# A change to a kernel

A Trainium2 kernel in raw Bass. Each change is traced through the code before it is run; then its result is given, and at the end why.

## The inputs

From the reference program:

~~~python
kernel_name = 'mk_adj_ffn_d1_adj_r2_a2bb0b'
_drawn_inputs = setup_inputs
def setup_inputs(seed: int=0):
    np.random.seed(seed)
    _w = jnp.asarray
    def _rec_inputs():
        import jax
        import jax.numpy as jnp
        _gk = jax.random.key(seed)
        x = -0.0002928 + 1 * jax.random.normal(jax.random.fold_in(_gk, 1), (2048, 256), jnp.float32)
        _w = (1.0 + jnp.arange(2048, dtype=jnp.float32)) ** (-0.5)
        _w = _w / _w.mean()
        _pij = jnp.clip(0.00195312 * _w[:, None] * _w[None, :], 0.0, 1.0)
        _a = jax.random.uniform(jax.random.fold_in(_gk, 2), (2048, 2048)) < _pij
        _a = jnp.logical_or(_a, jnp.eye(2048, dtype=bool))
        _af = _a.astype(jnp.float32)
        _af = _af * jax.random.uniform(jax.random.fold_in(_gk, 3), (2048, 2048), jnp.float32, 0.05, 1)
        adj = _af
        return (x, adj)
    x, adj = _rec_inputs()
    def _L0_gnn_setup():
        import jax, jax.numpy as jnp
        import numpy as np
        N = 4096
        DIN = 256
        DOUT = 256
        key = jax.random.key(seed)
        k1, k2, k3 = jax.random.split(key, 3)
        x = jax.random.normal(k1, (N, DIN), dtype=jnp.float32)
        adj = jax.random.uniform(k2, (N, N), dtype=jnp.float32)
        W = jax.random.normal(k3, (DIN, DOUT), dtype=jnp.float32) * (1.0 / np.sqrt(DIN))
        b = jnp.zeros((DOUT,), dtype=jnp.float32)
        return {'x': x, 'adj': adj, 'W': W, 'b': b}
    _L0_gnn_all = _L0_gnn_setup()
    _L0_gnn_in = {k: v for k, v in _L0_gnn_all.items() if k in ('W', 'b')}
    del _L0_gnn_all
    def _L0_ffn_setup():
        import jax, jax.numpy as jnp
        import numpy as np
        TOP_K = 2
        key = jax.random.key(seed)
        ks = jax.random.split(key, 4)
        B, S, D, H, E = (2, 2048, 256, 1024, 8)
        scale_in = 1.0 / np.sqrt(D)
        scale_h = 1.0 / np.sqrt(H)
        return {'x': jax.random.normal(ks[0], (B, S, D), dtype=jnp.float32), 'gate_w': jax.random.normal(ks[1], (D, E), dtype=jnp.float32) * scale_in, 'gate_b': jnp.zeros((E,), dtype=jnp.float32), 'w1': jax.random.normal(ks[2], (E, D, H), dtype=jnp.float32) * scale_in, 'b1': jnp.zeros((E, H), dtype=jnp.float32), 'w2': jax.random.normal(ks[3], (E, H, D), dtype=jnp.float32) * scale_h, 'b2': jnp.zeros((E, D), dtype=jnp.float32)}
    _L0_ffn_all = _L0_ffn_setup()
    _L0_ffn_in = {k: v for k, v in _L0_ffn_all.items() if k in ('gate_w', 'gate_b', 'w1', 'b1', 'w2', 'b2')}
    del _L0_ffn_all
    return {'x': x, 'adj': adj, 'L0_gnn_W': _L0_gnn_in['W'], 'L0_gnn_b': _L0_gnn_in['b'], 'L0_ffn_gate_w': _L0_ffn_in['gate_w'], 'L0_ffn_gate_b': _L0_ffn_in['gate_b'], 'L0_ffn_w1': _L0_ffn_in['w1'], 'L0_ffn_b1': _L0_ffn_in['b1'], 'L0_ffn_w2': _L0_ffn_in['w2'], 'L0_ffn_b2': _L0_ffn_in['b2']}
def setup_inputs(seed=0):
    import zlib
    import numpy as np
    out = dict(_drawn_inputs(seed))
    spreads = {'L0_gnn_b': (0.0, 0.1),
     'L0_ffn_gate_b': (0.0, 0.1),
     'L0_ffn_b1': (0.0, 0.296),
     'L0_ffn_b2': (0.0, 0.1)}
    factors = {}
    for name, (base, spread) in spreads.items():
        noise = np.random.default_rng([zlib.crc32(name.encode()), seed]).standard_normal(out[name].shape)
        drawn = base * np.exp(spread * noise) if base else spread * noise
        out[name] = jnp.asarray(drawn.astype(out[name].dtype))
    for name, factor in factors.items():
        out[name] = (out[name] * factor).astype(out[name].dtype)
    return out
~~~

## The kernel

This version passes the check below. Parts that the changes do not touch are left out, as marked.

~~~python
from contextlib import ExitStack
import concourse.bass as bass
from concourse import mybir
F32, F16, BF16 = mybir.dt.float32, mybir.dt.float16, mybir.dt.bfloat16
I32, U32 = mybir.dt.int32, mybir.dt.uint32
ACT, ALU, AX = mybir.ActivationFunctionType, mybir.AluOpType, mybir.AxisListType
P = 128
N, D, H, E, TOPK = 2048, 256, 1024, 8, 2
T = N // P
KD = D // P
HT = H // P
NT = TOPK * T + E - 1
REGION = N + P
EMPTY = E * REGION
ROW = D + E + 1
GATE0, IDCOL = D, D + E
EPS = 1e-5
XSCALE = 2.0 ** 11
EXPO_UNIT = 1 << 23
U = 4
EARLY = 4
ORDER = [0, 4, 1, 5, 2, 6, 3, 7, 8, 9, 10, 11, 12, 13, 14, 15]
BANKS = [0, 4, 0, 4, 1, 4, 1, 4, 0, 1, 4, 0, 1, 4, 0, 1]
HALF = [0, 0, 1, 0, 0, 0, 1, 0, 0, 0, 0, 0, 0, 0, 0, 0]
PREP = [0, 2, 1, 3, 4, 5, 6, 7]
RB = 3
LOOPS = NT // U
WCOLS = KD * H
def build(nc, t):
    ctx = ExitStack()
    with ctx:
        def sb(name, shape, dt=F32):
            return ctx.enter_context(nc.sbuf_tensor(name, shape, dt))
        def sem(name):
            return ctx.enter_context(nc.semaphore(name))
        arena = sb("arena", [P, T * N])
        x_all = sb("x_all", [P, T, D])
        Y = sb("Y", [P, T, D])
        stage = sb("stage", [P, 2, WCOLS])
        b2r = sb("b2r", [P, E, D])
        gnnb = sb("gnnb", [P, D])
        W = sb("W", [P, KD, D])
        gw = sb("gw", [P, KD, E])
        gb = sb("gb", [P, E])
        b1 = sb("b1", [P, E, HT])
        xn = sb("xn", [P, 2, D])
        xnT = sb("xnT", [P, 2, D])
        x1 = sb("x1", [P, 2, D])
        row = sb("row", [P, RB, ROW])
        red = sb("red", [P, 2, P])
        scratch = sb("scratch", [P, WCOLS // 2])
# ... lines 52 to 56 left out
        before = sb("before", [P, P], BF16)
        iota8 = sb("iota8", [P, E])
        eoff = sb("eoff", [P, E])
        tokid = sb("tokid", [P, T])
        iotat = sb("iotat", [P, NT])
        stats = sb("stats", [P, T, 6])
        mv = sb("mv", [P, T, 2])
        veps = sb("veps", [P, T])
        rstd = sb("rstd", [P, T])
# ... lines 66 to 89 left out
        ss = sb("ss", [P, E, 3])
# ... lines 91 to 94 left out
        sc = sb("sc", [P, E, 3], I32)
# ... lines 96 to 104 left out
        PS = ctx.enter_context(nc.psum_tensor("PS", [P, 8, 512], F32))
        halfwords = arena[:, :].bitcast(F16).rearrange("p (e w n) -> p e w n", e=E, w=2)
        w1v = halfwords[:, :, 0, :]
        w2v = halfwords[:, :, 1, :]
        def region(s):
            return PS[:, BANKS[s], HALF[s] * D:(HALF[s] + 1) * D]
        def turned(b):
            return PS[:, 2 + b, 0:D]
        def psum_Y(b):
            return PS[:, 4 + b, 0:D]
        def psum_sum(i):
            return PS[:, 6 + i % 2, 0:1]
        psum_norm, psum_rank = PS[:, 5, 0:3], PS[:, 7, 0:E]
        psum_logits, psum_count = PS[:, 6, 0:E], PS[:, 6, E:2 * E]
        def psum_h(h):
            return PS[:, h // 2, (h % 2) * P:(h % 2 + 1) * P]
        junk = scratch[:, :].bitcast(BF16)
        cmp = scratch[0:1, 0:2 * E * NT].rearrange("p (q e t) -> p q e t", q=2, e=E)
        xflat = x_all[:, :, :].rearrange("p t d -> p (t d)")
        yflat = Y[:, :, :].rearrange("p t d -> p (t d)")
        g = xflat[:, 0:2 * H].rearrange("p (b n) -> p b n", b=2)
        hs = xflat[:, 2 * H:4 * H].bitcast(F16).rearrange("p (b q n) -> p b q n", b=2, q=2)
# ... lines 127 to 131 left out
        lin = W[:, 0, :]
        tt = lin[0:1, 0:6 * NT].rearrange("p (q t) -> p q t", q=6)
        xs = nc.dram_tensor("xs", (EMPTY + P, ROW), F32).ap()
        out = t["out"]
        x_in, small_in, late_in = [sem("x_in0"), sem("x_in1")], sem("small_in"), sem("late_in")
        adj_in = [sem(f"adj_in{i}") for i in range(T)]
        w_in = [sem("w1_in"), sem("w2_in")]
        const_chain, consts = sem("const_chain"), sem("consts")
        dve_chain = sem("dve_chain")
        veps_ready, rstd_ready = sem("veps_ready"), sem("rstd_ready")
        xn_ready, xnT_psum, xnT_ready = sem("xn_ready"), sem("xnT_psum"), sem("xnT_ready")
        Y_psum, Y_ready = sem("Y_psum"), sem("Y_ready")
        red_ready, rowsum_ready = sem("red_ready"), sem("rowsum_ready")
        deg_ready, deg_pow, dinv_ready = sem("deg_ready"), sem("deg_pow"), sem("dinv_ready")
        agg_ready, lin_done, x1_ready, x1_stored = (
            sem("agg_ready"), sem("lin_done"), sem("x1_ready"), [sem("x1_stored0"), sem("x1_stored1")])
        veps2_ready, rstd2_ready = sem("veps2_ready"), sem("rstd2_ready")
        logits_psum, logits_read = sem("logits_psum"), sem("logits_read")
        cum_ready, rank_psum, rank_read = sem("cum_ready"), sem("rank_psum"), sem("rank_read")
        negm_ready, exp_ready = sem("negm_ready"), sem("exp_ready")
        row_hi, slot_ready, scattered = sem("row_hi"), sem("slot_ready"), sem("scattered")
        squares, norm_psum, norm_sum = sem("squares"), sem("norm_psum"), sem("norm_sum")
        scale_ready, hi_ready, lo_ready = sem("scale_ready"), sem("hi_ready"), sem("lo_ready")
        count_psum, tables, pads_in = sem("count_psum"), sem("tables"), sem("pads_in")
# ... lines 156 to 178 left out
            return u, j
        @block.sync
        def _(sp):
            for c in range(2):
                sp.dma_start(x_all[:, c * T // 2:(c + 1) * T // 2, :],
                             t["x"][:, c * T // 2:(c + 1) * T // 2, :]).then_inc(x_in[c], 16)
            for i in range(T):
                sp.dma_start(arena[:, i * N:(i + 1) * N], t["adjT"][i]).then_inc(adj_in[i], 16)
            sp.wait_ge(consts, 1)
            sp.dma_start(xs[EMPTY:EMPTY + P, :], pad[:, :]).then_inc(pads_in, 16)
            sp.dma_start(out[N:N + P, :], pad[:, 0:D]).then_inc(pads_in, 16)
            def load_expert(n):
                for q, src in enumerate(("w1", "w2")):
                    if n:
                        sp.wait_ge(lo_ready, 2 * n - 1 + q)
                    sp.dma_start(stage[:, q, :], t[src][PREP[n]]).then_inc(w_in[q], 16)
            load_expert(0)
            for s in range(T):
                sp.wait_ge(x1_ready, s + 1)
                i = ORDER[s]
                sp.dma_start(out[i * P:(i + 1) * P, :], x1[:, s % 2, :])\
                  .then_inc(x1_stored[s % 2], 16)
                if s % 2 == 0 and 2 <= s:
                    load_expert(s // 2)
            sp.wait_ge(tables, 1)
            for e in range(E):
                r = sp.value_load(ptab[0:1, e:e + 1], min_val=0, max_val=EMPTY - P)
                sp.dma_start(xs[bass.ds(r, P), :], pad[:, :]).then_inc(pads_in, 16)
            sp.wait_ge(pads_in, 16 * (E + 2))
            sp.wait_ge(scattered, 16 * TOPK * T)
            sp.wait_ge(agg_ready, T)
            def load_rows(u, j):
                if not (isinstance(u, int) and u == 0):
                    sp.wait_ge(added, (u - 1) * U * 16 + (j + 1) * 16)
                r = sp.value_load(rtab[0:1, bass.ds(u * U + j, 1)], min_val=0, max_val=EMPTY)
                sp.dma_start(xrow[:, j, :], xs[bass.ds(r, P), :]).then_inc(xrow_in[j], 16)
            tiles(load_rows)(sp)
        @block.gpsimd
        def _(pool):
            n = [0]
            def link(ins):
                n[0] += 1
                ins.then_inc(const_chain, 1)
                pool.wait_ge(const_chain, n[0])
            pool.memset(identf[:, :], 0.0)
            pool.memset(identh[:, :], 0.0)
# ... lines 225 to 241 left out
            iota(iotat[:, :], [[1, NT]], 0, 0)
            iota(pad[:, IDCOL:IDCOL + 1], [[0, 1]], N, 1).then_inc(consts, 1)
            def power(o, v):
                return pool.tensor_tensor(o, v, halves[:, 0:v.shape[1]], ALU.pow)
            pool.wait_ge(consts, 1)
            pool.wait_ge(veps_ready, 1)
            power(rstd[:, :], veps[:, :]).then_inc(rstd_ready, 1)
            for i in range(T):
                pool.wait_ge(deg_ready, i + 1)
                power(dpow[:, i:i + 1], dmax[:, i:i + 1]).then_inc(deg_pow, 1)
            for s in range(T + 2):
                if s < T:
                    pool.wait_ge(veps2_ready, s + 1)
                    power(rstd2[:, s % 2, :], veps2[:, s % 2, :]).then_inc(rstd2_ready, 1)
                if s >= 2:
                    pool.wait_ge(slot_ready, s - 1)
                    b = (s - 2) % RB
                    for k in range(TOPK):
                        pool.indirect_dma_start(
                            xs[:, :], bass.IndirectOffsetOnAxis(ap=slot[:, b, k:k + 1], axis=0),
                            row[:, b, :], None).then_inc(scattered, 16)
            for b in range(2):
                pool.wait_ge(x1_stored[b], 16 * T // 2)
            pool.wait_ge(pads_in, 16 * (E + 2))
            def add_rows(u, j):
                first = isinstance(u, int) and u == 0 and j == 0
                if not first:
                    pool.wait_ge(added, (u * U + j) * 16)
                    pool.sem_inc(pool_step, 1)
                pool.wait_ge(y_ready, u * U + j + 1)
                pool.sem_inc(pool_step, 1)
                pool.indirect_dma_start(
                    out[:, :], bass.IndirectOffsetOnAxis(ap=idu[:, j, :], axis=0),
                    yout[:, j % 2, :], None, compute_op=ALU.add).then_inc(added, 16)
            tiles(add_rows)(pool)
            pool.wait_ge(added, 16 * NT)
        @block.scalar
        def _(act):
            for dst, src in ((W, "W"), (gw, "gate_w"), (b1, "b1")):
                act.dma_start(dst[:, :, :], t[src]).then_inc(small_in, 16)
            for dst, src in ((gb, "gate_b"), (gnnb, "gnn_b")):
                act.dma_start(dst[:, :], t[src]).then_inc(small_in, 16)
            def copy_xnT(n):
                act.wait_ge(xnT_psum, n + 1)
                if n >= 2:
                    if n - 2 < T:
                        act.wait_ge(Y_psum, n - 1)
                    else:
                        act.wait_ge(logits_psum, n - T - 1)
                act.activation(xnT[:, n % 2, :], turned(n % 2), ACT.Copy).then_inc(xnT_ready, 1)
            def copy_Y(i):
                act.wait_ge(Y_psum, i + 1)
                act.wait_ge(dinv_ready, i + 1)
                act.activation(Y[:, i, :], psum_Y(i % 2), ACT.Copy, scale=dinv[:, i:i + 1])\
                   .then_inc(Y_ready, 1)
            for i in range(T + 2):
                if i < T:
                    copy_xnT(i)
                if i >= 2:
                    copy_Y(i - 2)
                if i == T // 2:
                    act.dma_start(b2r[:, :, :], t["b2"]).then_inc(late_in, 16)
            def square_sums(n):
                if n == 0:
                    act.wait_ge(small_in, 16 * 5)
                for q in range(2):
                    act.wait_ge(w_in[q], 16 * (n + 1))
                    if n or q:
                        act.wait_ge(squares, 3 * n + q)
                    act.activation(junk, stage[:, q, :], ACT.Square,
                                   accum_out=ss[:, n, q:q + 1]).then_inc(squares, 1)
                act.wait_ge(squares, 3 * n + 2)
                act.activation(junk[:, 0:HT], b1[:, PREP[n], :], ACT.Square,
                               accum_out=ss[:, n, 2:3]).then_inc(squares, 1)
            def hi_parts(n, need):
                e = PREP[n]
                act.wait_ge(scale_ready, n + 1)
                act.wait_ge(agg_ready, need)
                act.activation(w1v[:, e, 0:WCOLS], stage[:, 0, :], ACT.Copy,
                               scale=sc[:, e, 0:1].bitcast(F32)).then_inc(hi_ready, 1)
                act.activation(w2v[:, e, :].rearrange("p (h q d) -> p h q d", q=2, d=D)[:, :, 0, :],
                               stage[:, 1, :].rearrange("p (h d) -> p h d", d=D), ACT.Copy,
                               scale=sc[:, e, 1:2].bitcast(F32)).then_inc(hi_ready, 1)
            square_sums(0)
            for s in range(T + 2):
                if 1 <= s <= T:
                    copy_xnT(T + s - 1)
                    b = (s - 1) % 2
                    act.wait_ge(negm_ready, s)
                    act.activation(ex[:, b, :], lg[:, b, :], ACT.Exp, bias=negm[:, b, :],
                                   accum_out=sumex[:, b, :]).then_inc(exp_ready, 1)
                if s % 2 == 0 and s >= 2:
                    hi_parts(s // 2 - 1, min(s + 1, T))
                if s % 2 and 3 <= s < T:
                    square_sums(s // 2)
            def copy_xT(u, j):
                act.wait_ge(xT_psum, u * U + j + 1)
                act.sem_inc(act_step, 1)
                if not (isinstance(u, int) and u * U + j < 2):
                    act.wait_ge(h_psum, HT // 2 * (u * U + j - 1))
                    act.sem_inc(act_step, 1)
                act.activation(xT[:, j % 2, :], PS[:, 6 + j % 2, 0:D].bitcast(F16), ACT.Copy)\
                   .then_inc(xT_ready, 1)
            def gelus(u, j, rows=None):
                tau = u * U + j
                e = act.value_load(etab[0:1, bass.ds(tau, 1)], min_val=0, max_val=E - 1)
                for h in range(HT):
                    if h % 2 == 0:
                        act.wait_ge(h_psum, HT // 2 * tau + h // 2 + 1)
                        act.sem_inc(act_step, 1)
                    if h == 0 and not (isinstance(u, int) and tau < 2):
# ... lines 353 to 370 left out
        def _(dve):
            n = [0]
            def link(ins):
                n[0] += 1
                ins.then_inc(dve_chain, 1)
                dve.wait_ge(dve_chain, n[0])
            for i in range(T):
                if i % (T // 2) == 0:
                    dve.wait_ge(x_in[i // (T // 2)], 16)
                last = dve.bn_stats(stats[:, i, :], x_all[:, i, :])
            link(last)
            for i in range(T):
                last = dve.bn_aggr(mv[:, i, :], stats[:, i, :])
            link(last)
            dve.tensor_scalar(veps[:, :], mv[:, :, 1], EPS, None, ALU.add).then_inc(veps_ready, 1)
            dve.wait_ge(rstd_ready, 1)
            def degree(i):
                dve.wait_ge(rowsum_ready, i + 1)
                dve.tensor_copy(deg[:, i:i + 1], psum_sum(i))
                dve.tensor_scalar(dmax[:, i:i + 1], psum_sum(i), 2.0 ** -126, None,
                                  ALU.max).then_inc(deg_ready, 1)
            def inverse_root(i):
                dve.wait_ge(deg_pow, i + 1)
                dve.scalar_tensor_tensor(dinv[:, i:i + 1], deg[:, i:i + 1], 0.0,
                                         dpow[:, i:i + 1], ALU.is_gt, ALU.mult)\
                   .then_inc(dinv_ready, 1)
            for i in range(T + 2):
                if i < T:
                    if i >= 2:
                        dve.wait_ge(xnT_psum, i - 1)
                    dve.tensor_scalar(xn[:, i % 2, :], x_all[:, i, :], mv[:, i, 0:1],
                                      rstd[:, i:i + 1], ALU.subtract, ALU.mult)\
                       .then_inc(xn_ready, 1)
                    dve.wait_ge(adj_in[i], 16)
                    if i >= 2:
                        dve.wait_ge(rowsum_ready, i - 1)
                    dve.tensor_reduce(
                        red[:, i % 2, :],
                        arena[:, i * N:(i + 1) * N].rearrange("p (k c) -> p c k", k=T),
                        AX.X, ALU.add).then_inc(red_ready, 1)
                if 1 <= i <= T:
                    degree(i - 1)
                if i >= 2:
                    inverse_root(i - 2)
            dve.wait_ge(small_in, 16 * 5)
            def new_x(s):
                i, b = ORDER[s], s % 2
                dve.wait_ge(agg_ready, s + 1)
                if s == 0:
                    dve.wait_ge(dinv_ready, T)
                dve.scalar_tensor_tensor(lin, region(s), dinv[:, i:i + 1], gnnb[:, :],
                                         ALU.mult, ALU.add).then_inc(lin_done, 1)
                dve.wait_ge(lin_done, s + 1)
                if s >= 2:
                    dve.wait_ge(x1_stored[b], 16 * (s // 2))
                dve.scalar_tensor_tensor(x1[:, b, :], lin, 0.0, x_all[:, i, :],
                                         ALU.max, ALU.add).then_inc(x1_ready, 1)
                dve.wait_ge(x1_ready, s + 1)
                link(dve.bn_stats(stats2[:, b, :], x1[:, b, :]))
                link(dve.bn_aggr(mv2[:, b, :], stats2[:, b, :]))
                dve.tensor_scalar(veps2[:, b, :], mv2[:, b, 1:2], EPS, None, ALU.add)\
                   .then_inc(veps2_ready, 1)
            def normalise(s):
                b = s % 2
                dve.wait_ge(rstd2_ready, s + 1)
                dve.wait_ge(xnT_psum, T + s - 1)
                dve.tensor_scalar(xn[:, b, :], x1[:, b, :], mv2[:, b, 0:1], rstd2[:, b, :],
                                  ALU.subtract, ALU.mult).then_inc(xn_ready, 1)
                dve.wait_ge(xn_ready, T + s + 1)
                if s >= RB:
                    dve.wait_ge(scattered, 16 * TOPK * (s - RB + 1))
                words = row[:, s % RB, 0:D].bitcast(F16)
                dve.tensor_scalar(words[:, 0:D], xn[:, b, :], XSCALE, None, ALU.mult)\
                   .then_inc(row_hi, 1)
                dve.wait_ge(row_hi, s + 1)
                dve.scalar_tensor_tensor(words[:, D:2 * D], xn[:, b, :], XSCALE, words[:, 0:D],
                                         ALU.mult, ALU.subtract)
                dve.tensor_copy(row[:, s % RB, IDCOL:IDCOL + 1], tokid[:, ORDER[s]:ORDER[s] + 1])
            def choose(s):
                b = s % 2
                dve.wait_ge(logits_psum, s + 1)
                dve.tensor_tensor(lg[:, b, :], psum_logits, gb[:, :], ALU.add)\
                   .then_inc(logits_read, 1)
                dve.wait_ge(logits_read, s + 1)
                link(dve.max(top8[:, b, :], lg[:, b, :]))
                dve.tensor_scalar(negm[:, b, :], top8[:, b, 0:1], -1.0, None, ALU.mult)\
                   .then_inc(negm_ready, 1)
                link(dve.max_index(idx8[:, :], top8[:, b, :], lg[:, b, :]))
                link(dve.tensor_copy(idxf[:, :], idx8[:, 0:TOPK]))
                for k in range(TOPK):
                    last = dve.tensor_scalar(oh[:, b, k, :], iota8[:, :], idxf[:, k:k + 1], None,
                                             ALU.is_equal)
                link(last)
                link(dve.tensor_tensor(mask[:, b, :], oh[:, b, 0, :], oh[:, b, 1, :], ALU.add))
                dve.tensor_tensor(cum[:, s + 1, :], cum[:, s, :], mask[:, b, :], ALU.add)\
                   .then_inc(cum_ready, 1)
            def gates(s):
                b = s % 2
                dve.wait_ge(exp_ready, s + 1)
                link(dve.reciprocal(rsum[:, b, :], sumex[:, b, :]))
                dve.scalar_tensor_tensor(row[:, s % RB, GATE0:GATE0 + E], ex[:, b, :],
                                         rsum[:, b, :], mask[:, b, :], ALU.mult, ALU.mult)
            def slots(s):
                b = s % 2
                dve.wait_ge(rank_psum, s + 1)
                dve.tensor_tensor(base[:, :], psum_rank, eoff[:, :], ALU.add)\
                   .then_inc(rank_read, 1)
                dve.wait_ge(rank_read, s + 1)
                for k in range(TOPK):
                    last = dve.tensor_tensor_reduce(tmp8[:, k, :], oh[:, b, k, :], base[:, :],
                                                    1.0, 0.0, ALU.mult, ALU.add, slotf[:, k:k + 1])
                link(last)
                dve.tensor_copy(slot[:, s % RB, :], slotf[:, :]).then_inc(slot_ready, 1)
            def scales(n):
                e = PREP[n]
                dve.wait_ge(norm_psum, n + 1)
                link(dve.tensor_scalar(ntmp[:, :], psum_norm[:, 2:3], 2.0, None, ALU.mult))
                dve.tensor_copy(nsum[:, 0:2], psum_norm[:, 0:2])
                dve.scalar_tensor_tensor(nsum[:, 2:3], psum_norm[:, 0:1], 2.0 * D, ntmp[:, :],
                                         ALU.mult, ALU.add).then_inc(norm_sum, 1)
                dve.wait_ge(norm_sum, n + 1)
                link(dve.tensor_scalar(mexp[:, :], nsum[:, :].bitcast(I32), 24, None,
                                       ALU.logical_shift_right))
                dve.tensor_scalar(sc[:, e, :], mexp[:, :], -float(EXPO_UNIT),
                                  204.0 * EXPO_UNIT, ALU.mult, ALU.add).then_inc(scale_ready, 1)
                link(dve.tensor_scalar(inv[:, :], mexp[:, :], float(EXPO_UNIT),
                                       50.0 * EXPO_UNIT, ALU.mult, ALU.add))
                invf = inv[:, :].bitcast(F32)
                dve.tensor_scalar(inv1[:, e:e + 1], invf[:, 0:1], 1.0 / XSCALE, None, ALU.mult)
                dve.tensor_tensor(inv2[:, e:e + 1], invf[:, 1:2], invf[:, 2:3], ALU.mult)
            def lo_parts(n):
                e = PREP[n]
                w2 = w2v[:, e, :].rearrange("p (h q d) -> p h q d", q=2, d=D)
                outs = w1v[:, e, WCOLS:2 * WCOLS], w2[:, :, 1, :]
                his = w1v[:, e, 0:WCOLS], w2[:, :, 0, :]
                src = stage[:, 0, :], stage[:, 1, :].rearrange("p (h d) -> p h d", d=D)
                for q in range(2):
                    dve.wait_ge(hi_ready, 2 * n + q + 1)
                    dve.scalar_tensor_tensor(outs[q], src[q], sc[:, e, q:q + 1].bitcast(F32),
                                             his[q], ALU.mult, ALU.subtract).then_inc(lo_ready, 1)
            for s in range(T + 2):
                if s < T:
                    new_x(s)
                if 1 <= s <= T:
                    choose(s - 1)
                if s % 2 == 0 and s >= 2:
                    scales(s // 2 - 1)
                if s < T:
                    normalise(s)
                if 1 <= s <= T:
                    gates(s - 1)
                if s >= 2:
                    slots(s - 2)
                if s % 2 == 0 and s >= 2:
                    lo_parts(s // 2 - 1)
            dve.wait_ge(count_psum, 1)
            dve.tensor_scalar(tli[:, 0, :], psum_count, float(P - 1), None, ALU.add)
            link(dve.tensor_tensor(ptab[0:1, :], psum_count[0:1, :], eoff[0:1, :], ALU.add))
# ... lines 529 to 547 left out
            dve.tensor_scalar(etab[:, :], tt[:, 0, :], float(E - 1), None, ALU.min)
            dve.tensor_scalar(rtab[:, :], tt[:, 4, :], float(EMPTY), None, ALU.min)\
               .then_inc(tables, 1)
            dve.wait_ge(tables, 1)
            def split(u, j, halves_):
                tau = u * U + j
                e = dve.value_load(etab[0:1, bass.ds(tau, 1)], min_val=0, max_val=E - 1)
                s = sc[:, :, :].bitcast(F32)[:, bass.ds(e, 1), 2:3].rearrange("p a b -> p (a b)")
                half = H // 2
                for q in halves_:
                    cols = slice(q * half, (q + 1) * half)
                    dve.wait_ge(g_ready, HT * tau + (q + 1) * HT // 2)
                    dve.sem_inc(dve_step, 1)
                    if q == 0 and not (isinstance(u, int) and tau < 2):
                        dve.wait_ge(y_psum, tau - 1)
                        dve.sem_inc(dve_step, 1)
                    dve.tensor_scalar(hs[:, j % 2, 0, cols], g[:, j % 2, cols], s, None,
                                      ALU.mult).then_inc(h_hi, 1)
                    dve.wait_ge(h_hi, 2 * tau + q + 1)
                    dve.sem_inc(dve_step, 1)
                    dve.scalar_tensor_tensor(hs[:, j % 2, 1, cols], g[:, j % 2, cols], s,
                                             hs[:, j % 2, 0, cols], ALU.mult, ALU.subtract)\
                       .then_inc(h_split, 1)
# ... lines 571 to 609 left out
        def _(pe):
# ... lines 611 to 626 left out
            def rowsum(i):
                pe.wait_ge(red_ready, i + 1)
                if i >= 2:
                    pe.wait_ge(deg_ready, i - 1)
                pe.matmul(psum_sum(i), red[:, i % 2, :], onesf[:, 0:1], start=True,
                          stop=True).then_inc(rowsum_ready, 1)
            half = T // 2
            def adj_product(s, ks, first=False):
                i, r = ORDER[s], region(s)
                before_it = [p for p in range(s) if BANKS[p] == BANKS[s]]
                if before_it and not first:
                    pe.wait_ge(lin_done, before_it[-1] + 1)
                for k in ks:
                    if s == 0 or first:
                        pe.wait_ge(Y_ready, k + 1)
                    c = i * N + k * P
                    last = pe.matmul(r, arena[:, c:c + P], Y[:, k, :],
                                     start=(k == 0 and not (i < EARLY and i % 2)),
                                     stop=(k == T - 1), skip_group_check=True)
                if ks[-1] == T - 1:
                    last.then_inc(agg_ready, 1)
            def logits(s):
                pe.wait_ge(xnT_ready, T + s + 1)
                if s:
                    pe.wait_ge(logits_read, s)
                for k in range(KD):
                    last = pe.matmul(psum_logits, xnT[:, s % 2, k * P:(k + 1) * P], gw[:, k, :],
                                     start=(k == 0), stop=(k == KD - 1))
                last.then_inc(logits_psum, 1)
            def ranks(s):
                pe.wait_ge(cum_ready, s + 1)
                if s:
                    pe.wait_ge(rank_read, s)
                pe.matmul(psum_rank, before[:, :], mask[:, s % 2, :], start=True, stop=False)
                pe.matmul(psum_rank, onesb[:, :], cum[:, s, :], start=False, stop=True)\
                  .then_inc(rank_psum, 1)
            def norms(n):
                pe.wait_ge(squares, 3 * n + 3)
                if n:
                    pe.wait_ge(norm_sum, n)
                pe.matmul(psum_norm, onesf[:, :], ss[:, n, :], start=True, stop=True)\
                  .then_inc(norm_psum, 1)
            pe.wait_ge(consts, 1)
            pe.wait_ge(small_in, 16 * 5)
            early = [(ORDER.index(i), range(a, a + half // 2))
                     for i in range(EARLY) for a in (0, half // 2)]
# ... lines 673 to 678 left out
                    rowsum(i)
                if i > half:
                    adj_product(*early[i - half - 1], first=True)
            for s in range(T + 2):
                if s < T:
                    done = half if ORDER[s] < EARLY else 0
                    cuts = [done, done + (3 if not done else 1), done + (T - done) // 2, T]
                    adj_product(s, range(cuts[0], cuts[1]))
                if s % 2 and s >= 3:
                    norms((s - 3) // 2)
                if s < T:
                    adj_product(s, range(cuts[1], cuts[2]))
                if 1 <= s <= T:
                    transposes(T + s - 1)
                if s >= 2:
                    ranks(s - 2)
                if s < T:
                    adj_product(s, range(cuts[2], T))
                if 1 <= s <= T:
                    logits(s - 1)
            pe.wait_ge(logits_read, T)
            pe.matmul(psum_count, onesb[:, :], cum[:, T, :], start=True, stop=True)\
              .then_inc(count_psum, 1)
            pe.wait_ge(rank_read, T)
            pe.wait_ge(lo_ready, 2 * E)
            def expert(u, j):
                return pe.value_load(etab[0:1, bass.ds(u * U + j, 1)], min_val=0, max_val=E - 1)
# ... lines 706 to 771 left out
def kernel(**inputs):
# ... lines 773 to 792 left out
    t = {k[:-3]: nc.dram_tensor(k, v.shape, F32, kind="ExternalInput").ap()
         for k, v in arrays.items()}
    t["out"] = nc.dram_tensor("y_out", (N + P, D), F32, kind="ExternalOutput").ap()
# ... lines 796 to 799 left out
~~~

## The check

Each version is built for the chip and then run in the instruction-level simulator with its race detector on. The run must end, and the outputs must be finite and agree with the reference within bounds. A version can fail by a data race, a semaphore race, a deadlock, NaN or inf, wrong values, a read of memory that it has not written, or a refusal by the build. The simulator fills memory that was never written with NaN and refuses most reads of bytes that still belong to an earlier tile.

## Change 1, to the kernel above

~~~diff
--- before.py
+++ after.py
@@ -23,6 +23,7 @@
 BANKS = [0, 4, 0, 4, 1, 4, 1, 4, 0, 1, 4, 0, 1, 4, 0, 1]
 HALF = [0, 0, 1, 0, 0, 0, 1, 0, 0, 0, 0, 0, 0, 0, 0, 0]
 PREP = [0, 2, 1, 3, 4, 5, 6, 7]
+XG = 4
 RB = 3
 LOOPS = NT // U
 WCOLS = KD * H
@@ -34,9 +35,8 @@
         def sem(name):
             return ctx.enter_context(nc.semaphore(name))
         arena = sb("arena", [P, T * N])
-        x_all = sb("x_all", [P, T, D])
         Y = sb("Y", [P, T, D])
-        stage = sb("stage", [P, 2, WCOLS])
+        stage = sb("stage", [P, 2, 2, WCOLS])
         b2r = sb("b2r", [P, E, D])
         gnnb = sb("gnnb", [P, D])
         W = sb("W", [P, KD, D])
@@ -45,6 +45,7 @@
         b1 = sb("b1", [P, E, HT])
         xn = sb("xn", [P, 2, D])
         xnT = sb("xnT", [P, 2, D])
+        nmr = sb("nmr", [P, T])
         x1 = sb("x1", [P, 2, D])
         row = sb("row", [P, RB, ROW])
         red = sb("red", [P, 2, P])
@@ -120,7 +121,8 @@
             return PS[:, h // 2, (h % 2) * P:(h % 2 + 1) * P]
         junk = scratch[:, :].bitcast(BF16)
         cmp = scratch[0:1, 0:2 * E * NT].rearrange("p (q e t) -> p q e t", q=2, e=E)
-        xflat = x_all[:, :, :].rearrange("p t d -> p (t d)")
+        xflat = stage[:, 0, :, :].rearrange("p q n -> p (q n)")
+        x_all = xflat.rearrange("p (t d) -> p t d", d=D)
         yflat = Y[:, :, :].rearrange("p t d -> p (t d)")
         g = xflat[:, 0:2 * H].rearrange("p (b n) -> p b n", b=2)
         hs = xflat[:, 2 * H:4 * H].bitcast(F16).rearrange("p (b q n) -> p b q n", b=2, q=2)
@@ -133,12 +135,14 @@
         tt = lin[0:1, 0:6 * NT].rearrange("p (q t) -> p q t", q=6)
         xs = nc.dram_tensor("xs", (EMPTY + P, ROW), F32).ap()
         out = t["out"]
-        x_in, small_in, late_in = [sem("x_in0"), sem("x_in1")], sem("small_in"), sem("late_in")
+        x_in = [sem(f"x_in{g}") for g in range(XG)]
+        small_in, late_in = sem("small_in"), sem("late_in")
+        again_in = [sem("again_in0"), sem("again_in1")]
         adj_in = [sem(f"adj_in{i}") for i in range(T)]
-        w_in = [sem("w1_in"), sem("w2_in")]
+        w_in = [[sem("w1_in0"), sem("w2_in0")], [sem("w1_in1"), sem("w2_in1")]]
         const_chain, consts = sem("const_chain"), sem("consts")
         dve_chain = sem("dve_chain")
-        veps_ready, rstd_ready = sem("veps_ready"), sem("rstd_ready")
+        veps_ready, rstd_ready, nmr_ready = sem("veps_ready"), sem("rstd_ready"), sem("nmr_ready")
         xn_ready, xnT_psum, xnT_ready = sem("xn_ready"), sem("xnT_psum"), sem("xnT_ready")
         Y_psum, Y_ready = sem("Y_psum"), sem("Y_ready")
         red_ready, rowsum_ready = sem("red_ready"), sem("rowsum_ready")
@@ -179,27 +183,41 @@
             return u, j
         @block.sync
         def _(sp):
-            for c in range(2):
-                sp.dma_start(x_all[:, c * T // 2:(c + 1) * T // 2, :],
-                             t["x"][:, c * T // 2:(c + 1) * T // 2, :]).then_inc(x_in[c], 16)
+            G = T // XG
             for i in range(T):
+                if i < XG:
+                    sp.dma_start(x_all[:, i * G:(i + 1) * G, :],
+                                 t["x"][:, i * G:(i + 1) * G, :]).then_inc(x_in[i], 16)
                 sp.dma_start(arena[:, i * N:(i + 1) * N], t["adjT"][i]).then_inc(adj_in[i], 16)
+            sp.dma_start(b2r[:, :, :], t["b2"]).then_inc(late_in, 16)
             sp.wait_ge(consts, 1)
             sp.dma_start(xs[EMPTY:EMPTY + P, :], pad[:, :]).then_inc(pads_in, 16)
             sp.dma_start(out[N:N + P, :], pad[:, 0:D]).then_inc(pads_in, 16)
-            def load_expert(n):
-                for q, src in enumerate(("w1", "w2")):
-                    if n:
-                        sp.wait_ge(lo_ready, 2 * n - 1 + q)
-                    sp.dma_start(stage[:, q, :], t[src][PREP[n]]).then_inc(w_in[q], 16)
-            load_expert(0)
+            def load_weights(n, q):
+                if n == 1:
+                    sp.wait_ge(xn_ready, T)
+                if n >= 2:
+                    sp.wait_ge(lo_ready, 2 * (n - 2) + q + 1)
+                sp.dma_start(stage[:, (n + 1) % 2, q, :], t[("w1", "w2")[q]][PREP[n]])\
+                  .then_inc(w_in[n % 2][q], 16)
+            def load_x(s):
+                sp.dma_start(x1[:, s % 2, :], t["x"][:, ORDER[s], :]).then_inc(again_in[s % 2], 16)
+            load_x(0)
+            load_x(1)
+            for n in range(2):
+                for q in range(2):
+                    load_weights(n, q)
             for s in range(T):
                 sp.wait_ge(x1_ready, s + 1)
                 i = ORDER[s]
                 sp.dma_start(out[i * P:(i + 1) * P, :], x1[:, s % 2, :])\
                   .then_inc(x1_stored[s % 2], 16)
-                if s % 2 == 0 and 2 <= s:
-                    load_expert(s // 2)
+                if s >= 1 and s + 1 < T:
+                    sp.wait_ge(x1_stored[(s + 1) % 2], 16 * ((s + 1) // 2))
+                    sp.wait_ge(xn_ready, T + s)
+                    load_x(s + 1)
+                if s >= 2 and s // 2 + 1 < E:
+                    load_weights(s // 2 + 1, s % 2)
             sp.wait_ge(tables, 1)
             for e in range(E):
                 r = sp.value_load(ptab[0:1, e:e + 1], min_val=0, max_val=EMPTY - P)
@@ -244,9 +262,12 @@
             def power(o, v):
                 return pool.tensor_tensor(o, v, halves[:, 0:v.shape[1]], ALU.pow)
             pool.wait_ge(consts, 1)
-            pool.wait_ge(veps_ready, 1)
-            power(rstd[:, :], veps[:, :]).then_inc(rstd_ready, 1)
+            G = T // XG
             for i in range(T):
+                if i < XG:
+                    pool.wait_ge(veps_ready, i + 1)
+                    power(rstd[:, i * G:(i + 1) * G], veps[:, i * G:(i + 1) * G])\
+                        .then_inc(rstd_ready, 1)
                 pool.wait_ge(deg_ready, i + 1)
                 power(dpow[:, i:i + 1], dmax[:, i:i + 1]).then_inc(deg_pow, 1)
             for s in range(T + 2):
@@ -294,46 +315,52 @@
                 act.wait_ge(dinv_ready, i + 1)
                 act.activation(Y[:, i, :], psum_Y(i % 2), ACT.Copy, scale=dinv[:, i:i + 1])\
                    .then_inc(Y_ready, 1)
+            def normalise_x(i):
+                act.wait_ge(nmr_ready, i // (T // XG) + 1)
+                if i >= 2:
+                    act.wait_ge(xnT_psum, i - 1)
+                act.activation(xn[:, i % 2, :], x_all[:, i, :], ACT.Identity,
+                               bias=nmr[:, i:i + 1], scale=rstd[:, i:i + 1]).then_inc(xn_ready, 1)
+            normalise_x(0)
             for i in range(T + 2):
+                if i + 1 < T:
+                    normalise_x(i + 1)
                 if i < T:
                     copy_xnT(i)
                 if i >= 2:
                     copy_Y(i - 2)
-                if i == T // 2:
-                    act.dma_start(b2r[:, :, :], t["b2"]).then_inc(late_in, 16)
-            def square_sums(n):
-                if n == 0:
-                    act.wait_ge(small_in, 16 * 5)
-                for q in range(2):
-                    act.wait_ge(w_in[q], 16 * (n + 1))
-                    if n or q:
-                        act.wait_ge(squares, 3 * n + q)
-                    act.activation(junk, stage[:, q, :], ACT.Square,
-                                   accum_out=ss[:, n, q:q + 1]).then_inc(squares, 1)
-                act.wait_ge(squares, 3 * n + 2)
-                act.activation(junk[:, 0:HT], b1[:, PREP[n], :], ACT.Square,
-                               accum_out=ss[:, n, 2:3]).then_inc(squares, 1)
-            def hi_parts(n, need):
+            def square_sum(n, q):
+                act.wait_ge(w_in[n % 2][q], 16 * (n // 2 + 1))
+                if n or q:
+                    act.wait_ge(squares, 3 * n + q)
+                act.activation(junk, stage[:, (n + 1) % 2, q, :], ACT.Square,
+                               accum_out=ss[:, n, q:q + 1]).then_inc(squares, 1)
+                if q == 1:
+                    act.wait_ge(squares, 3 * n + 2)
+                    act.activation(junk[:, 0:HT], b1[:, PREP[n], :], ACT.Square,
+                                   accum_out=ss[:, n, 2:3]).then_inc(squares, 1)
+            def hi_part(n, q):
                 e = PREP[n]
+                w2 = w2v[:, e, :].rearrange("p (h q d) -> p h q d", q=2, d=D)
+                outs = w1v[:, e, 0:WCOLS], w2[:, :, 0, :]
+                src = (stage[:, (n + 1) % 2, 0, :],
+                       stage[:, (n + 1) % 2, 1, :].rearrange("p (h d) -> p h d", d=D))
                 act.wait_ge(scale_ready, n + 1)
-                act.wait_ge(agg_ready, need)
-                act.activation(w1v[:, e, 0:WCOLS], stage[:, 0, :], ACT.Copy,
-                               scale=sc[:, e, 0:1].bitcast(F32)).then_inc(hi_ready, 1)
-                act.activation(w2v[:, e, :].rearrange("p (h q d) -> p h q d", q=2, d=D)[:, :, 0, :],
-                               stage[:, 1, :].rearrange("p (h d) -> p h d", d=D), ACT.Copy,
-                               scale=sc[:, e, 1:2].bitcast(F32)).then_inc(hi_ready, 1)
-            square_sums(0)
-            for s in range(T + 2):
-                if 1 <= s <= T:
+                act.wait_ge(agg_ready, min(2 * n + 2 + q, T))
+                act.activation(outs[q], src[q], ACT.Copy,
+                               scale=sc[:, e, q:q + 1].bitcast(F32)).then_inc(hi_ready, 1)
+            act.wait_ge(small_in, 16 * 5)
+            for s in range(T + 1):
+                if s >= 1:
                     copy_xnT(T + s - 1)
+                if s < T:
+                    square_sum(s // 2, s % 2)
+                if s >= 1:
                     b = (s - 1) % 2
                     act.wait_ge(negm_ready, s)
                     act.activation(ex[:, b, :], lg[:, b, :], ACT.Exp, bias=negm[:, b, :],
                                    accum_out=sumex[:, b, :]).then_inc(exp_ready, 1)
-                if s % 2 == 0 and s >= 2:
-                    hi_parts(s // 2 - 1, min(s + 1, T))
-                if s % 2 and 3 <= s < T:
-                    square_sums(s // 2)
+                    hi_part((s - 1) // 2, (s - 1) % 2)
             def copy_xT(u, j):
                 act.wait_ge(xT_psum, u * U + j + 1)
                 act.sem_inc(act_step, 1)
@@ -374,16 +401,22 @@
                 n[0] += 1
                 ins.then_inc(dve_chain, 1)
                 dve.wait_ge(dve_chain, n[0])
-            for i in range(T):
-                if i % (T // 2) == 0:
-                    dve.wait_ge(x_in[i // (T // 2)], 16)
-                last = dve.bn_stats(stats[:, i, :], x_all[:, i, :])
-            link(last)
-            for i in range(T):
-                last = dve.bn_aggr(mv[:, i, :], stats[:, i, :])
-            link(last)
-            dve.tensor_scalar(veps[:, :], mv[:, :, 1], EPS, None, ALU.add).then_inc(veps_ready, 1)
-            dve.wait_ge(rstd_ready, 1)
+            G = T // XG
+            def statistics(g):
+                dve.wait_ge(x_in[g], 16)
+                for i in range(g * G, (g + 1) * G):
+                    last = dve.bn_stats(stats[:, i, :], x_all[:, i, :])
+                link(last)
+                for i in range(g * G, (g + 1) * G):
+                    last = dve.bn_aggr(mv[:, i, :], stats[:, i, :])
+                link(last)
+                dve.tensor_scalar(veps[:, g * G:(g + 1) * G], mv[:, g * G:(g + 1) * G, 1], EPS,
+                                  None, ALU.add).then_inc(veps_ready, 1)
+            def shift(g):
+                part = slice(g * G, (g + 1) * G)
+                dve.wait_ge(rstd_ready, g + 1)
+                dve.scalar_tensor_tensor(nmr[:, part], mv[:, part, 0], -1.0, rstd[:, part],
+                                         ALU.mult, ALU.mult).then_inc(nmr_ready, 1)
             def degree(i):
                 dve.wait_ge(rowsum_ready, i + 1)
                 dve.tensor_copy(deg[:, i:i + 1], psum_sum(i))
@@ -394,13 +427,10 @@
                 dve.scalar_tensor_tensor(dinv[:, i:i + 1], deg[:, i:i + 1], 0.0,
                                          dpow[:, i:i + 1], ALU.is_gt, ALU.mult)\
                    .then_inc(dinv_ready, 1)
+            statistics(0)
+            shift(0)
             for i in range(T + 2):
                 if i < T:
-                    if i >= 2:
-                        dve.wait_ge(xnT_psum, i - 1)
-                    dve.tensor_scalar(xn[:, i % 2, :], x_all[:, i, :], mv[:, i, 0:1],
-                                      rstd[:, i:i + 1], ALU.subtract, ALU.mult)\
-                       .then_inc(xn_ready, 1)
                     dve.wait_ge(adj_in[i], 16)
                     if i >= 2:
                         dve.wait_ge(rowsum_ready, i - 1)
@@ -408,6 +438,10 @@
                         red[:, i % 2, :],
                         arena[:, i * N:(i + 1) * N].rearrange("p (k c) -> p c k", k=T),
                         AX.X, ALU.add).then_inc(red_ready, 1)
+                if i + 1 < XG:
+                    statistics(i + 1)
+                if 1 <= i < XG:
+                    shift(i)
                 if 1 <= i <= T:
                     degree(i - 1)
                 if i >= 2:
@@ -421,9 +455,8 @@
                 dve.scalar_tensor_tensor(lin, region(s), dinv[:, i:i + 1], gnnb[:, :],
                                          ALU.mult, ALU.add).then_inc(lin_done, 1)
                 dve.wait_ge(lin_done, s + 1)
-                if s >= 2:
-                    dve.wait_ge(x1_stored[b], 16 * (s // 2))
-                dve.scalar_tensor_tensor(x1[:, b, :], lin, 0.0, x_all[:, i, :],
+                dve.wait_ge(again_in[b], 16 * (s // 2 + 1))
+                dve.scalar_tensor_tensor(x1[:, b, :], lin, 0.0, x1[:, b, :],
                                          ALU.max, ALU.add).then_inc(x1_ready, 1)
                 dve.wait_ge(x1_ready, s + 1)
                 link(dve.bn_stats(stats2[:, b, :], x1[:, b, :]))
@@ -436,16 +469,18 @@
                 dve.wait_ge(xnT_psum, T + s - 1)
                 dve.tensor_scalar(xn[:, b, :], x1[:, b, :], mv2[:, b, 0:1], rstd2[:, b, :],
                                   ALU.subtract, ALU.mult).then_inc(xn_ready, 1)
+            def split_row(s):
+                b = s % 2
                 dve.wait_ge(xn_ready, T + s + 1)
                 if s >= RB:
                     dve.wait_ge(scattered, 16 * TOPK * (s - RB + 1))
                 words = row[:, s % RB, 0:D].bitcast(F16)
                 dve.tensor_scalar(words[:, 0:D], xn[:, b, :], XSCALE, None, ALU.mult)\
                    .then_inc(row_hi, 1)
+                dve.tensor_copy(row[:, s % RB, IDCOL:IDCOL + 1], tokid[:, ORDER[s]:ORDER[s] + 1])
                 dve.wait_ge(row_hi, s + 1)
                 dve.scalar_tensor_tensor(words[:, D:2 * D], xn[:, b, :], XSCALE, words[:, 0:D],
                                          ALU.mult, ALU.subtract)
-                dve.tensor_copy(row[:, s % RB, IDCOL:IDCOL + 1], tokid[:, ORDER[s]:ORDER[s] + 1])
             def choose(s):
                 b = s % 2
                 dve.wait_ge(logits_psum, s + 1)
@@ -498,31 +533,34 @@
                 invf = inv[:, :].bitcast(F32)
                 dve.tensor_scalar(inv1[:, e:e + 1], invf[:, 0:1], 1.0 / XSCALE, None, ALU.mult)
                 dve.tensor_tensor(inv2[:, e:e + 1], invf[:, 1:2], invf[:, 2:3], ALU.mult)
-            def lo_parts(n):
+            def lo_part(n, q):
                 e = PREP[n]
                 w2 = w2v[:, e, :].rearrange("p (h q d) -> p h q d", q=2, d=D)
                 outs = w1v[:, e, WCOLS:2 * WCOLS], w2[:, :, 1, :]
                 his = w1v[:, e, 0:WCOLS], w2[:, :, 0, :]
-                src = stage[:, 0, :], stage[:, 1, :].rearrange("p (h d) -> p h d", d=D)
-                for q in range(2):
-                    dve.wait_ge(hi_ready, 2 * n + q + 1)
-                    dve.scalar_tensor_tensor(outs[q], src[q], sc[:, e, q:q + 1].bitcast(F32),
-                                             his[q], ALU.mult, ALU.subtract).then_inc(lo_ready, 1)
-            for s in range(T + 2):
-                if s < T:
-                    new_x(s)
-                if 1 <= s <= T:
-                    choose(s - 1)
-                if s % 2 == 0 and s >= 2:
-                    scales(s // 2 - 1)
-                if s < T:
-                    normalise(s)
-                if 1 <= s <= T:
-                    gates(s - 1)
+                src = (stage[:, (n + 1) % 2, 0, :],
+                       stage[:, (n + 1) % 2, 1, :].rearrange("p (h d) -> p h d", d=D))
+                dve.wait_ge(hi_ready, 2 * n + q + 1)
+                dve.scalar_tensor_tensor(outs[q], src[q], sc[:, e, q:q + 1].bitcast(F32),
+                                         his[q], ALU.mult, ALU.subtract).then_inc(lo_ready, 1)
+            for s in range(T):
+                new_x(s)
                 if s >= 2:
                     slots(s - 2)
-                if s % 2 == 0 and s >= 2:
-                    lo_parts(s // 2 - 1)
+                if s >= 1:
+                    choose(s - 1)
+                normalise(s)
+                if s % 2:
+                    scales(s // 2)
+                split_row(s)
+                if s >= 1:
+                    gates(s - 1)
+                if 1 <= s < T - 1:
+                    lo_part((s - 1) // 2, (s - 1) % 2)
+            slots(T - 2)
+            choose(T - 1)
+            gates(T - 1)
+            slots(T - 1)
             dve.wait_ge(count_psum, 1)
             dve.tensor_scalar(tli[:, 0, :], psum_count, float(P - 1), None, ALU.add)
             link(dve.tensor_tensor(ptab[0:1, :], psum_count[0:1, :], eoff[0:1, :], ALU.add))
@@ -548,6 +586,8 @@
             dve.tensor_scalar(etab[:, :], tt[:, 0, :], float(E - 1), None, ALU.min)
             dve.tensor_scalar(rtab[:, :], tt[:, 4, :], float(EMPTY), None, ALU.min)\
                .then_inc(tables, 1)
+            for q in range(2):
+                lo_part(E - 1, q)
             dve.wait_ge(tables, 1)
             def split(u, j, halves_):
                 tau = u * U + j
@@ -679,13 +719,13 @@
                     rowsum(i)
                 if i > half:
                     adj_product(*early[i - half - 1], first=True)
-            for s in range(T + 2):
+            for s in range(T + 1):
                 if s < T:
                     done = half if ORDER[s] < EARLY else 0
-                    cuts = [done, done + (3 if not done else 1), done + (T - done) // 2, T]
+                    cuts = [done, done + (3 if not done else 1), T - 4, T]
                     adj_product(s, range(cuts[0], cuts[1]))
-                if s % 2 and s >= 3:
-                    norms((s - 3) // 2)
+                if s % 2 == 0 and s >= 2:
+                    norms(s // 2 - 1)
                 if s < T:
                     adj_product(s, range(cuts[1], cuts[2]))
                 if 1 <= s <= T:
@@ -694,8 +734,9 @@
                     ranks(s - 2)
                 if s < T:
                     adj_product(s, range(cuts[2], T))
-                if 1 <= s <= T:
+                if s >= 1:
                     logits(s - 1)
+            ranks(T - 1)
             pe.wait_ge(logits_read, T)
             pe.matmul(psum_count, onesb[:, :], cum[:, T, :], start=True, stop=True)\
               .then_inc(count_psum, 1)
~~~

### Trace

1. Hunks in order.
- `XG = 4` is added.
- `x_all` loses its own buffer and becomes a view of `stage[:, 0]`. `stage` gets two slots. `nmr` [128,16] is added.
- Semaphores: `x_in` has four, `again_in` two and `w_in` 2x2, and `nmr_ready` is new.
- Sync: x arrives in four parts, `b2r` loads here, weights load by half, and x is reloaded into `x1`.
- Pool: the root of `veps` is taken in four groups inside the `deg_ready` loop.
- Scalar: `normalise_x` writes `xn`. `square_sum` and `hi_part` go one half at a time.
- Vector, first phase: `statistics(g)` and `shift(g)` are added, and the `xn` write goes.
- Vector, second phase: `x1` is updated in place, `split_row` is separated, `slots` moves first, and `lo_part` works by half with the last expert after `tables`.
- Tensor: `cuts`, `norms` and the last `ranks` move.

2. Shapes of the alias. `stage[:, 0, :, :]` holds 2*2048 = 4096 floats, and x needs 16*256 = 4096. The growth of `stage` equals the removed `x_all`, so only the 64 bytes of `nmr` are new. The view `xflat.rearrange("p (t d) -> p t d", d=D)` matches the old shape.

3. Can a weight load destroy x early? Expert n uses slot (n+1)%2, so n=0 takes slot 1 and n=1 takes slot 0. For n=1 the line is `sp.wait_ge(xn_ready, T)`. Each `normalise_x` waits on `nmr_ready`, which follows the statistics of its group, so all 16 `xn_ready` increments cover every read of x. For n=2, q=0 the wait is `lo_ready` 1, and for n=7, q=1 it is 12. These are the low parts of experts 0 and 5, the former tenants. The slot is free each time.

4. Operands. `normalise_x` is an activation with per-partition scale and bias, computing scale*x + bias = rstd*x - mean*rstd. `nmr` is written by `shift` from `mv` and `rstd`, and the scalar engine waits `nmr_ready` i//4+1. All of it lies in SBUF. The form and the first writer are sound, provided `shift` runs.

5. First-phase progress is now traced, since the grouped root sits in a loop with another wait.
- Pool, i=0: `pool.wait_ge(veps_ready, 1)`, root of group 0, `rstd_ready` = 1, then `pool.wait_ge(deg_ready, i + 1)` = 1.
- Pool, i=1: `veps_ready` 2, root of group 1, `rstd_ready` = 2, then `deg_ready` 2.
- Vector prologue: `statistics(0)` gives `veps_ready` = 1, and `shift(0)` waits `rstd_ready` 1, which Pool supplies with no degree needed.
- Vector, i=0: waits `adj_in[0]`, reduces into `red[0]`, and `statistics(1)` gives `veps_ready` = 2. `1 <= i < XG` is false for `shift`, and `1 <= i <= T` is false for `degree`.
- Vector, i=1: reduces into `red[1]`, and `statistics(2)` gives `veps_ready` = 3. Then comes `shift(1)`, whose first line is `dve.wait_ge(rstd_ready, g + 1)`, that is 2. Only afterwards comes `degree(0)`.

6. Can `rstd_ready` reach 2 there? Its only increments are Pool's group roots. The second is behind `pool.wait_ge(deg_ready, 1)` of Pool's i=0. `deg_ready` is incremented only in `degree`, on Vector, and `degree(0)` stands after `shift(1)` in the same i=1 body. The earlier `statistics` calls do not raise it. Vector waits for Pool's second root, Pool waits for Vector's first degree, and each wait precedes the increment the other needs. This is a cycle for every DMA timing.

7. Could another engine break it? Tensor's `rowsum(0)` can raise `rowsum_ready`, but that feeds only Vector waits. Scalar can run `normalise_x` 0 to 3 on `nmr_ready` 1, but neither writes `deg_ready` nor `rstd_ready`. The trip i=1 therefore never ends; trips 2, 3 and the last are not reached. The old code took a single root before any degree wait and had no such cycle.

8. Second phase, x reload. At s=1 sync waits `x1_stored[0]` 16 and `xn_ready` 17 before `load_x(2)`. At s=14 it waits `x1_stored[1]` 112 and `xn_ready` 30. Store and normalisation have both finished with the buffer, and Vector waits `again_in[b]` 16*(s//2+1). That handshake closes.

9. Arena overwrite by `hi_part`. Each expert covers two adjacency blocks, and the wait is `min(2 * n + 2 + q, T)`. n=0,q=1 writes block 1, product index 2, needing 3 and waiting for 3. n=2,q=1 writes block 3, index 6, needing 7 and waiting for 7. n=7 waits for 16. The tight cases are met exactly.

10. Moving `slots(s - 2)` ahead of `split_row(s)` raises a question about `scattered`. At s=3 the wait is 32. `slots(1)` has already released the scatter of row 1, while nobody has waited for row 0. So 64 increments may be in flight and row 1's can help meet 32. The Trainium skill (DMA: Bandwidth & Descriptors) warns that two DMAs in flight on one semaphore can satisfy a wait before the earlier one has landed. Row slot 0 is then rewritten. Before the change, only row 0's scatters had been released at that wait. This is a second suspect, of kind C, in a later phase.

11. Last expert after `tables`. `lo_part(7, q)` reads slot 0, later reused by `g` and `hs`. Tensor holds the expert phase at `pe.wait_ge(lo_ready, 2 * E)`, and `g` follows its products, so that reuse is ordered.

12. Weighing. The cycle of steps 5 and 6 lies in the second trip of the first phase and holds on every schedule. The `scattered` count of step 10 is reached only if the first phase ends. The forecast is a deadlock between Vector at `rstd_ready` 2 and Pool at `deg_ready` 1.

Verdict before the run: it deadlocks (chance of passing: 2 in 100).

### Result

The version deadlocked.

~~~text
DeadlockException: Deadlock detected!
simulate(): machine quiescent with 21 timeline(s) still parked — deadlock:
  core 0 I-2212: parked on SemWait { wait: SyncWait { sync_type: semaphore, id: 132, ant_name: Some("rstd_ready"), wait_mode: sem_ge_imm, wait_value: Some(2), wait_reg: None }, receive_overhead_ns: 7 }
  core 0 I-4349: parked on SemWait { wait: SyncWait { sync_type: semaphore, id: 139, ant_name: Some("red_ready"), wait_mode: sem_ge_imm, wait_value: Some(3), wait_reg: None }, receive_overhead_ns: 12 }
  core 0 I-533: parked on SemWait { wait: SyncWait { sync_type: semaphore, id: 141, ant_name: Some("deg_ready"), wait_mode: sem_ge_imm, wait_value: Some(1), wait_reg: None }, receive_overhead_ns: 35 }
[cut]
~~~

## Trying a fix

Steps 5 and 6 found it: Vector is parked at `rstd_ready` 2 in `shift(1)`, Pool at `deg_ready` 1, and `red_ready` 3 follows; the message is cut. `shift(i)` must follow `degree(i - 1)`. Step 10's `scattered` overlap is mended too: each slot release waits for earlier scatters.

~~~diff
--- before.py
+++ after.py
@@ -441,8 +441,8 @@
                 if i + 1 < XG:
                     statistics(i + 1)
+                if 1 <= i <= T:
+                    degree(i - 1)
                 if 1 <= i < XG:
                     shift(i)
-                if 1 <= i <= T:
-                    degree(i - 1)
                 if i >= 2:
                     inverse_root(i - 2)
@@ -473,6 +473,4 @@
                 b = s % 2
                 dve.wait_ge(xn_ready, T + s + 1)
-                if s >= RB:
-                    dve.wait_ge(scattered, 16 * TOPK * (s - RB + 1))
                 words = row[:, s % RB, 0:D].bitcast(F16)
                 dve.tensor_scalar(words[:, 0:D], xn[:, b, :], XSCALE, None, ALU.mult)\
@@ -516,4 +514,6 @@
                                                     1.0, 0.0, ALU.mult, ALU.add, slotf[:, k:k + 1])
                 link(last)
+                if s:
+                    dve.wait_ge(scattered, 16 * TOPK * s)
                 dve.tensor_copy(slot[:, s % RB, :], slotf[:, :]).then_inc(slot_ready, 1)
             def scales(n):
~~~

`degree(0)` now supplies Pool's first degree before `shift(1)` needs the second root; trips 2 and 3 close alike. In `slots(s)` exactly 32*s scatter increments have been released when 32*s is awaited, and that wait precedes `split_row(s + 2)`, so row reuse stays guarded. Pool's scatter s-1 needs only `veps2_ready` s+2, already given. The phases the deadlock hid, and left-out lines, remain the risk. Chance of passing: 83 in 100.

The patched version passed the check.

The pass confirms that the first phase ends and every later wait is met. The patch cures the cycle; it was not run on a chip. The `scattered` mend was not tested alone. It gives up overlap between rows' scatters, and the waits in `slots(14)` and `slots(15)` guard no row reuse. The forecast says "needs only `veps2_ready` s+2", but Pool's scatter s-1 also needs `slot_ready` s, likewise already given.

## Why change 1 failed

The deciding rule comes from the code: two in-order instruction streams each wait for an increment that stands later in the other. Before the change, Pool took its one root ahead of every degree wait. A chip would hang too, because the Trainium skill (Debugging Trainium Hangs) names an unsatisfiable set of semaphore waits as a cause (not run).

The trace in hindsight. The forecast of the deadlock was right, and steps 5 and 6 decided it. Step 1 says that `slots` moves first in the second phase; it stands after `new_x(s)`, which changes nothing in the later steps. Step 11 leans on left-out lines for the order of `g` after Tensor's products, and step 7's reach to `normalise_x(3)` needs the partly left-out `transposes`. Step 10's doubt about `scattered` is not settled by the deadlock, since that phase was not reached, nor by the pass, since the patch had mended it. By the code it stands: at `s = 3` four scatters can be in flight, worth 64, against a wait for 32. Nothing orders row 1's increments after that wait or after all of row 0's, since a DMA's packets may be spread over engines that are not ordered. The patched version does not have it, because `slots(1)` waits for 32 before it releases row 1.

To carry over. When one early bulk step is split into groups inside a loop that also waits for per-trip work, write out both engines' waits and increments for each trip that needs a new group, and check that neither engine waits for a group whose producer still needs an increment placed later on the waiting engine.
